# A change to a kernel

A Trainium2 kernel in raw Bass. Each change is traced through the code before it is run; then its result is given, and at the end why.

## The inputs

From the reference program:

~~~python
kernel_name = 'mk_adaln_attn_ffn_d1_seqx_r8_4a5e8a'
~~~

The reference program's inputs, by name, type and shape:

~~~text
x: float32 [32, 32, 256]
cond_2048: float32 [32, 256]
L0_cond_W_ih: float32 [256, 768]
L0_cond_W_hh: float32 [256, 768]
L0_cond_b_ih: float32 [768]
L0_cond_b_hh: float32 [768]
L0_attn_W_delta: float32 [256, 128]
L0_attn_W_dt: float32 [128, 256]
L0_attn_b_dt: float32 [256]
L0_attn_W_B: float32 [256, 16]
L0_attn_W_C: float32 [256, 16]
L0_attn_A_log: float32 [256, 16]
L0_attn_D: float32 [256]
L0_cond2_W_emb: float32 [256, 512]
L0_cond2_b_emb: float32 [512]
L0_cond2_g_norm: float32 [256]
L0_cond2_W_qkv: float32 [256, 768]
L0_cond2_g_q: float32 [16]
L0_cond2_g_k: float32 [16]
L0_cond2_W_out: float32 [256, 256]
L0_ffn_w1: float32 [1024, 256]
L0_ffn_b1: float32 [1024]
L0_ffn_ln_g: float32 [1024]
L0_ffn_ln_b: float32 [1024]
L0_ffn_w2: float32 [256, 1024]
L0_ffn_b2: float32 [256]
~~~

## The kernel

This version passes the check below. Parts that the changes do not touch are left out, as marked.

~~~python
from contextlib import ExitStack
import concourse.bass as bass
from concourse import mybir
F32 = mybir.dt.float32
BF16 = mybir.dt.bfloat16
ALU = mybir.AluOpType
ACT = mybir.ActivationFunctionType
AX = mybir.AxisListType
P = 128
B = 32
T = 32
D = 256
Q = D // P
N = 16
R = 128
TC = 4
NBLK = T // TC
STEP = Q * B
BLK = TC * STEP
W = STEP * N
PAD = TC
# ... lines 22 to 25 left out
TILES = B * T // P
MAGIC = 1.5 * 2.0 ** 23
EPS_Q, EPS_F = 1e-6, 1e-5
# ... lines 29 to 31 left out
def build(nc, t_in, out):
    with ExitStack() as ctx:
# ... lines 34 to 37 left out
        def sem(name):
            return ctx.enter_context(nc.semaphore(name))
        xT = sb("xT", [P, Q, T * B])
        w_ih = sb("w_ih", [P, Q, 3 * D])
        w_hh = sb("w_hh", [P, Q, 4, 3 * STEP])
# ... lines 43 to 46 left out
        w_emb = sb("w_emb", [P, Q, 2 * D])
        w_qkv = sb("w_qkv", [P, Q, 3 * D])
        w_out = sb("w_out", [P, Q, D])
        head_ones = sb("head_ones", [P, P])
        mean_ones = sb("mean_ones", [P, P])
# ... lines 52 to 58 left out
        mod = sb("mod", [P, 2 * Q, B])
        gq = sb("gq", [P, 1])
        gk = sb("gk", [P, 2])
# ... lines 62 to 74 left out
        giT = sb("giT", [P, 4, 512])
        gi = sb("gi", [P, T, 4 * STEP])
        hg = sb("hg", [P, 2, TC, STEP])
        hs = sb("hs", [P, 2, TC, Q, B])
# ... lines 79 to 85 left out
        low = sb("low", [P, TC * B])
        sp_e = sb("sp_e", [P, TC, Q, B])
        sp_l = sb("sp_l", [P, TC, Q, B])
        deltaT = sb("deltaT", [P, TC, Q, B])
        delta_g = sb("delta_g", [P, 2, TC, STEP])
        u_g = sb("u_g", [P, 2, TC, STEP])
        decay = sb("decay", [P, 2, Q, N, 32])
        fed = sb("fed", [P, TC, Q, N, 32])
        kept = sb("kept", [P, Q, N, 32])
# ... lines 95 to 100 stand in the diff
        prep = [banks[:, 2], banks[:, 3]]
        ys = [banks[:, 4], banks[:, 5]]
# ... lines 103 to 122 stand in the diff
        y_int = r3[:, 0:2048].bitcast(BF16).rearrange("p (k c) -> p k c", k=4)
        yiT = r3[:, 2048:4096].bitcast(BF16).rearrange("p (k j c) -> p k j c", k=4, j=FK)
        res = giT[:].rearrange("p k c -> p (k c)").rearrange("p (i c) -> p i c", i=TILES)
        outs = r2[:, 6144:8192].rearrange("p (i c) -> p i c", i=TILES)
        xiT = w_hh[:].rearrange("p q j c -> p (q j c)")[:, 0:T * B].bitcast(BF16).rearrange("p (i q c) -> p i q c", i=TILES, q=Q)
        r4 = state[:].rearrange("p k q n c -> p (k q n c)")
        x_rnd = r4.rearrange("p (i c) -> p i c", i=TILES)
        x_int = w_ih[:].rearrange("p q c -> p (q c)")[:, 0:T * B].bitcast(BF16).rearrange("p (i c) -> p i c", i=TILES)
# ... lines 131 to 144 left out
        read_pool = sem("read_pool")
# ... lines 146 to 175 left out
        read_ready = sem("read_ready")
        y_done = sem("y_done")
        yT_ready = sem("yT_ready")
        x2_ready = sem("x2_ready")
# ... lines 180 to 186 left out
        mod_ready = sem("mod_ready")
        winv_ready = sem("winv_ready")
        wq_done = sem("wq_done")
        small_ready = sem("small_ready")
        x2c_ready = sem("x2c_ready")
        sq_ready = sem("sq_ready")
        ssq_psum = sem("ssq_psum")
        ln_ready = sem("ln_ready")
        rstd_ready = sem("rstd_ready")
# ... lines 196 to 206 stand in the diff
        s_psum = sem("s_psum")
        mx_ready = sem("mx_ready")
        sub_ready = sem("sub_ready")
        exp_ready = sem("exp_ready")
# ... lines 211 to 253 left out
        res_ready = sem("res_ready")
# ... lines 255 to 257 left out
        LOADS_X = [(w_ih, "w_ih"), (cols, "cols")]
        LOADS = [(h_init, "h_init"), (ident, "ident"), (b_hn, "b_hn"), (w_hh, "w_hh"),
                 (w_delta, "w_delta"), (w_bc, "w_bc"), (w_dt, "w_dt"), (a_log, "a_log"), (eye, "eye")]
        LOADS_B = [(w_emb, "w_emb"), (mean_ones, "mean_ones"), (w_out, "w_out"),
                   (w_qkv, "w_qkv"), (head_ones, "head_ones")]
        PROJ = [(g, c0, cn) for c0, cn in ((0, 2 * TC * B), (256, 384), (640, 384)) for g in range(6)]
        AHEAD = 6
        PROJ_BANKS = ys + spare
        SUM_FROM = (0, 0, 3, 8, N)
        def projections(i, s):
            return range(AHEAD + 2 * s, AHEAD + 2 * s + 2) if i == 0 else range(AHEAD + 8 + s, AHEAD + 9 + s)
# ... lines 269 to 274 stand in the diff
            return 4 * (i % 2) if i < HALF else 4
        def hidden_bank(i):
            return 2 if i > HALF and i % 2 else 6
        def wait_normed(engine, i):
# ... lines 279 to 281 left out
        def _(sp):
            sp.dma_start(xT[:, :, 0:256], t_in["xT"][:, :, 0:256]).then_inc(loaded_x, 16)
# ... lines 284 to 287 left out
            sp.dma_start(xT[:, :, 256:], t_in["xT"][:, :, 256:]).then_inc(loaded_xr, 16)
# ... lines 289 to 291 left out
            for tile, name in ((b1_all, "b1"), (ln_g_all, "ln_g"), (ln_b_all, "ln_b"), (b2_all, "b2")):
                sp.dma_start(tile[:], t_in[name].broadcast_to(list(tile.shape))).then_inc(loaded_b, 16)
# ... lines 294 to 297 left out
        B_IH, B_HH, B_DT, D_SKIP, B_EMB, G_NORM, G_Q, G_K, EVEN = 0, 6, 12, 14, 16, 20, 22, 23, 24
        ALL_B = 16 * (len(LOADS_B) + 4)
        @block.tensor
        def _(pe):
            def project(k):
# ... lines 303 to 308 left out
                for q in range(Q):
                    mm = pe.matmul(bank[:, 0:cn], w_ih[:, q, g * P:(g + 1) * P], xT[:, q, c0:c0 + cn],
# ... lines 311 to 317 left out
            def gru(i, par, s):
# ... lines 319 to 326 left out
                for q in range(Q):
                    for j in range(4):
                        mm = pe.matmul(bank[32 * j:32 * j + 32, 0:3 * STEP], prev[:, q, :], w_hh[:, q, j, :],
                                       start=False, stop=(q == Q - 1))
                mm.then_inc(gates_ready, 1)
            def low_rank(i, par):
# ... lines 333 to 336 left out
                for q in range(Q):
                    mm = pe.matmul(bank[:, 384:512], w_delta[:, q, :], hs[:, 1 - par, :, q, :],
                                   start=(q == 0), stop=(q == Q - 1))
                mm.then_inc(low_psum, 1)
            def step_size(i, par):
# ... lines 342 to 344 left out
                for q in range(Q):
                    mm = pe.matmul(bank[:, 128:384].rearrange("p (t q b) -> p t q b", t=TC, q=Q)[:, :, q, :],
                                   w_dt[:, q * P:(q + 1) * P], low[:], start=True, stop=True)
                mm.then_inc(v_psum, 1)
            def sum_states(i, par, s):
                bank = ys[1 - par]
                if s == 1:
                    pe.wait_ge(read_ready, count(i, 1, -1))
                    pe.wait_ge(read_pool, count(i, 3, -3))
                for n in range(SUM_FROM[s], SUM_FROM[s + 1]):
                    mm = pe.matmul(bank[:, 0:BLK], ident[:],
                                   read[:, 1 - par, :, :, n, :].rearrange("p t q c -> p (t q) c"),
                                   start=(n == 0), stop=(n == N - 1))
                if s == TC - 1:
                    mm.then_inc(y_done, 1)
# ... lines 360 to 366 left out
            def modulation():
                pe.wait_ge(loaded_b, ALL_B)
                for c in range(2 * Q):
                    for q in range(Q):
                        pe.matmul(prep[1][:, c * B:(c + 1) * B], w_emb[:, q, c * P:(c + 1) * P], h_init[:, q, :],
                                  start=(q == 0), stop=(q == Q - 1))
                pe.wait_ge(wsum_ready, 4)
                for half in range(2):
# ... lines 375 to 380 stand in the diff
                        gru(i, par, s)
                    if isinstance(i, int) and i < 2:
                        for k in projections(i, s):
                            project(k)
                        if i == 1 and s == 0:
                            modulation()
                    if do_big and s == 0:
                        decay_rates(i, par, 0)
                    if s == 0 and do_prep:
                        if not do_gru:
                            pe.wait_ge(h_ready, T + 1)
                        low_rank(i, par)
                    if do_big and s + 1 < TC:
                        decay_rates(i, par, s + 1)
                    if s == 1 and do_prep:
# ... lines 396 to 401 stand in the diff
            pe.wait_ge(rates_ready, Q)
            with pe.Fori(1, NBLK // 2) as m:
                for par in range(2):
# ... lines 405 to 441 stand in the diff
                for q in range(Q):
                    mm = pe.matmul(banks[:, 4 + i % 2, 0:D], xn[:, q, i * P:(i + 1) * P], w_qkv[:, q, 2 * D:3 * D],
                                   start=(q == 0), stop=(q == Q - 1))
# ... lines 445 to 451 stand in the diff
                    pe.wait_ge(sub_ready, i - 1)
                for half in range(Q):
                    for g in range(4):
                        for r in range(4):
                            c = i * P + 32 * r
                            mm = pe.matmul(banks[32 * r:32 * r + 32, 4 * (i % 2) + g, 64 * half:64 * half + 64],
                                           qT[32 * g:32 * g + 32, half, c:c + 32],
                                           k_split[32 * g:32 * g + 32, half, :, c:c + 32], start=True, stop=True)
                mm.then_inc(s_psum, 1)
            def values(i):
                if i == 0:
                    pe.wait_ge(sub_ready, TILES)
                if 2 <= i <= HALF:
                    pe.wait_ge(zc_ready, i - 1)
                if i == HALF:
                    pe.wait_ge(oT_ready, HALF)
                if i > HALF:
# ... lines 469 to 471 left out
                for half in range(Q):
                    for r in range(4):
                        for g in range(4):
                            f = half * P + 32 * g
                            mm = pe.matmul(banks[32 * g:32 * g + 32, values_bank(i) + r, 64 * half:64 * half + 64],
# ... lines 477 to 479 left out
            def project_out(i):
                pe.wait_ge(oT_ready, i + 1)
                if i >= HALF:
                    pe.wait_ge(zc_ready, i)
                for q in range(Q):
                    mm = pe.matmul(banks[:, z_bank(i), 256:512], oT[:, i % 2, q, :], w_out[:, q, :],
                                   start=(q == 0), stop=(q == Q - 1))
                mm.then_inc(z_psum, 1)
            def turn_x(half):
# ... lines 489 to 492 left out
                for i in range(HALF):
                    for q in range(Q):
                        mm = pe.transpose(at[:, i, q], x_int[:, half * HALF + i, q * P:(q + 1) * P], ident_b[:])
                mm.then_inc(xt_psum, 1)
            def first_layer(i):
                pe.wait_ge(xt_ready, i // HALF + 1)
                if i > HALF + 1:
# ... lines 500 to 503 left out
                for n in range(2):
                    for q in range(Q):
                        mm = pe.matmul(banks[:, bank + n], xiT[:, i, q, :],
                                       w1i[:, q, n * 512:(n + 1) * 512], start=(q == 0), stop=(q == Q - 1))
                mm.then_inc(h_psum, 1)
            for i in range(TILES):
                logits(i)
            for i in range(TILES):
                values(i)
                if i >= 1:
                    project_out(i - 1)
                if i == HALF:
# ... lines 516 to 523 stand in the diff
            def turn_h(i):
                pe.wait_ge(yq2, i + 1)
                if i >= 2:
                    pe.wait_ge(yt_ready, i - 1)
                at = banks[:, i % 2].bitcast(BF16)
                for j in range(FK):
                    mm = pe.transpose(at[:, j * P:(j + 1) * P], y_int[:, i % 4, j * P:(j + 1) * P], ident_b[:])
                mm.then_inc(yt_psum, 1)
            def second_layer(i):
# ... lines 533 to 535 left out
                for j in range(FK):
                    mm = pe.matmul(banks[:, 2 + i % 2, 0:D], yiT[:, i % 4, j, :], w2i[:, j, :],
                                   start=(j == 0), stop=(j == FK - 1))
                mm.then_inc(o_psum, 1)
# ... lines 540 to 545 left out
        def _(act):
            def project(k):
# ... lines 548 to 551 left out
                act.activation(giT[:, k % 4, 0:cn], PROJ_BANKS[k % 4][:, 0:cn], ACT.Identity,
                               bias=b_rzn[:, g:g + 1]).then_inc(gi_sb, 1)
# ... lines 554 to 573 left out
            def exp_decay(i, s):
                for q in range(Q):
# ... lines 576 to 578 left out
                    act.activation(decay[:, s % 2, q].rearrange("p n c -> p (n c)"), spare[q][:], ACT.Exp,
                                   scale=-1.0).then_inc(decay_ready, 1)
            def copy_low(i, par):
                act.wait_ge(low_psum, count(i, 1, 0))
                act.activation(low[:], prep[1 - par][:, 384:512], ACT.Copy).then_inc(low_ready, 1)
                for q in range(Q):
                    to = x2T[:, q, :, bass.ds(i * TC + (PAD - TC), TC)].rearrange("p b t -> p t b")
                    act.activation(to, hs[:, 1 - par, :, q, :], ACT.Copy,
                                   scale=cols[:, D_SKIP + q:D_SKIP + q + 1]).then_inc(dh_ready, 1)
            def soft_exp(i, par):
                act.wait_ge(v_psum, count(i, 1, 0))
                for q in range(Q):
                    act.activation(sp_e[:, :, q, :],
                                   prep[1 - par][:, 128:384].rearrange("p (t q b) -> p t q b", t=TC, q=Q)[:, :, q, :],
                                   ACT.Exp, bias=cols[:, B_DT + q:B_DT + q + 1]).then_inc(spe_ready, 1)
            def soft_log(i, par):
                act.wait_ge(spm_ready, count(i, 1, 0))
                act.activation(sp_l[:], sp_e[:], ACT.Ln, bias=1.0).then_inc(spl_ready, 1)
            def spread_steps(i, par):
                act.wait_ge(delta_ready, count(i, 2, 0))
                if isinstance(i, int) and i == 1:
                    act.wait_ge(zeroed, 2)
# ... lines 601 to 606 stand in the diff
                        gru_rz(i, s)
                        gru_n(i, s)
                    if isinstance(i, int) and i < 2:
                        for k in projections(i, s):
                            project(k)
                    if isinstance(i, int) and i == 0 and s >= 2:
                        weight_sum(2 * s - 4)
                        weight_sum(2 * s - 3)
                    if do_big and s == 0:
                        exp_decay(i, 0)
                    if do_prep and s == 0:
                        copy_low(i, par)
                    if do_big and s + 1 < TC:
                        exp_decay(i, s + 1)
                    if do_prep and s == 1:
                        soft_exp(i, par)
                    if do_prep and s == 2:
# ... lines 624 to 629 stand in the diff
                for par in range(2):
# ... lines 631 to 657 stand in the diff
            for i in range(TILES):
                act.wait_ge(sub_ready, i + 1)
                act.activation(e_all[:, i], e_all[:, i], ACT.Exp).then_inc(exp_ready, 1)
            def even_heads(i):
                act.wait_ge(pv_psum, i + 1)
                o_of = banks[:, values_bank(i):values_bank(i) + 4, 0:128].rearrange("p r (h e c) -> p h e r c", h=Q, e=2)
                if i >= 2:
                    act.wait_ge(z_psum, i - 1)
                for half in range(Q):
                    act.activation(oT[:, i % 2, half].rearrange("p (r c) -> p r c", r=4), o_of[:, half, 0], ACT.Copy,
                                   scale=cols[:, EVEN:EVEN + 1]).then_inc(oe_ready, 1)
            def take_z(i):
                act.wait_ge(z_psum, i + 1)
                act.activation(z_tok[:, i], banks[:, z_bank(i), 256:512], ACT.Copy).then_inc(zc_ready, 1)
# ... lines 672 to 674 left out
                act.activation(unused[:, 0:D], z_tok[:, i], ACT.Square, accum_out=st[:, 0, i:i + 1]).then_inc(zsq_ready, 1)
            def copy_x(half):
                act.wait_ge(xt_psum, half + 1)
                act.activation(xiT[:, half * HALF:(half + 1) * HALF].rearrange("p i q c -> p (i q c)"), banks[:, 5].bitcast(BF16),
                               ACT.Copy).then_inc(xt_ready, 1)
# ... lines 680 to 709 left out
            def scale_round(pair):
                act.wait_ge(ysc_ready, pair + 1)
                act.wait_ge(ymx_ready, 2 * pair + 2)
                for i in (2 * pair, 2 * pair + 1):
                    act.activation(h_act[:, i], h_act[:, i], ACT.Identity, scale=st2[:, 7, i:i + 1],
                                   bias=MAGIC).then_inc(yr_ready, 1)
# ... lines 716 to 724 left out
        def _(dve):
# ... lines 726 to 752 left out
            def gru_end(i, par, s):
# ... lines 754 to 761 left out
                dve.scalar_tensor_tensor(hg[:, par, s], z_h2[:], 0.5, z_n[:],
                                         ALU.mult, ALU.add).then_inc(hg_ready, 1)
# ... lines 764 to 767 left out
            def states_of(par, s, which):
                at = 2 * N * s + N * which
                return bc[:, par, at:at + N].unsqueeze(1).broadcast_to([P, Q, N]).unsqueeze(3).broadcast_to([P, Q, N, 32])
            def feed(i, par, s):
# ... lines 772 to 775 left out
                dve.tensor_tensor(fed[:, s], over_n(u_g[:, par], s), states_of(par, s, 0), ALU.mult).then_inc(fed_ready, 1)
            def keep(i, par, s):
                dve.wait_ge(decay_ready, count(i, Q * TC, Q * s + 2 * Q - 2 * Q * TC))
                dve.wait_ge(state_ready, count(i, TC, s - TC))
                dve.tensor_tensor(kept[:], decay[:, s % 2], state[:, (s + 1) % 2], ALU.mult).then_inc(kept_ready, 1)
            def read_out(i, par, s):
                dve.wait_ge(state_ready, count(i, TC, s + 1 - TC))
                dve.tensor_tensor(read[:, par, s], state[:, s % 2], states_of(par, s, 1), ALU.mult).then_inc(read_ready, 1)
            def turn_y(i, par):
# ... lines 785 to 790 stand in the diff
                dve.tensor_tensor(to, yT[:].rearrange("p t q b -> p (q b) t"), to, ALU.add).then_inc(x2_ready, 1)
            def make_rates():
                dve.wait_ge(a_ready_s, 1)
                for q in range(Q):
                    dve.tensor_tensor(rates[:, q], a_pos[:, q].unsqueeze(2).broadcast_to([P, N, 32]),
                                      eye[:].unsqueeze(1).broadcast_to([P, N, 32]), ALU.mult).then_inc(rates_ready, 1)
            def set_up():
                dve.wait_ge(emb_psum, 1)
                for c in range(2 * Q):
                    dve.tensor_scalar(mod[:, c], prep[1][:, c * B:(c + 1) * B], cols[:, B_EMB + c:B_EMB + c + 1], None,
                                      ALU.add).then_inc(emb_taken, 1)
                dve.tensor_scalar(w_scale[:], prep[1][:, 4 * B:4 * B + 2], 1.0 / F, LEAST, ALU.mult, ALU.max).then_inc(emb_taken, 1)
                dve.wait_ge(emb_taken, 5)
                for q in range(Q):
                    dve.tensor_scalar(mod[:, q], mod[:, q], 1.0, cols[:, G_NORM + q:G_NORM + q + 1], ALU.add,
                                      ALU.mult).then_inc(mod_ready, 1)
                dve.reciprocal(w_inv[:], w_scale[:]).then_inc(winv_ready, 1)
                dve.tensor_copy(ident_b[:], ident[:]).then_inc(small_ready, 1)
                dve.tensor_scalar(gq[:], cols[:, G_Q:G_Q + 1], DH ** -0.5, None, ALU.mult).then_inc(small_ready, 1)
                for e in range(2):
                    dve.tensor_tensor(gk[:, e:e + 1], cols[:, G_K:G_K + 1], cols[:, EVEN + e:EVEN + e + 1], ALU.mult).then_inc(small_ready, 1)
                for q in range(Q):
                    dve.tensor_tensor(w_out[:, q, q * P:(q + 1) * P], w_out[:, q, q * P:(q + 1) * P], ident[:], ALU.add).then_inc(small_ready, 1)
            def quantise_weight(step):
                for w, to in enumerate((w1i[:].rearrange("p q c -> p (q c)"), w2i[:].rearrange("p q c -> p (q c)"))):
                    if step == 0:
                        dve.wait_ge(winv_ready, 1)
                        op = dve.tensor_scalar(w_raw[:, w], w_raw[:, w], w_inv[:, w:w + 1], MAGIC, ALU.mult, ALU.add)
                    elif step == 1:
                        dve.wait_ge(wq_done, w + 1)
                        op = dve.tensor_scalar(w_raw[:, w], w_raw[:, w], -MAGIC, -1.0, ALU.add, ALU.max)
                    else:
# ... lines 823 to 828 stand in the diff
                for s in range(TC):
                    if do_gru:
                        gru_mid(i, par, s)
                    if do_prep and s == 2:
# ... lines 833 to 836 left out
                    if do_prep and s == 3:
                        dve.wait_ge(spl_ready, count(i, 1, 0))
                        for q in range(Q):
                            dve.scalar_tensor_tensor(
                                deltaT[:, :, q, :],
                                prep[1 - par][:, 128:384].rearrange("p (t q b) -> p t q b", t=TC, q=Q)[:, :, q, :],
                                cols[:, B_DT + q:B_DT + q + 1], sp_l[:, :, q, :], ALU.add, ALU.max).then_inc(delta_ready, 1)
                    if do_gru:
                        gru_end(i, par, s)
                    if do_prep and s == 3:
# ... lines 847 to 850 left out
                        dve.tensor_tensor(u_g[:, 1 - par], delta_g[:, 1 - par], hg[:, 1 - par], ALU.mult).then_inc(ug_ready, 1)
                    if isinstance(i, int) and i < 2:
                        for k in projections(i, s):
                            project(k)
                    if isinstance(i, int) and i == 0 and s == 3:
                        make_rates()
                    if isinstance(i, int) and i == 1:
# ... lines 858 to 863 left out
                    if do_prep and s == 0:
                        dve.wait_ge(low_ready, count(i, 1, 0))
                        if not (isinstance(i, int) and i < 2):
                            dve.wait_ge(read_pool, count(i, 3, -3))
# ... lines 868 to 873 stand in the diff
            body(1, 1, True, True, False, False)
            dve.wait_ge(wq_done, 6)
            with dve.Fori(1, NBLK // 2) as m:
                for par in range(2):
# ... lines 878 to 913 stand in the diff
                dve.tensor_reduce(mx[:, i].rearrange("p (g h) -> p g h", g=4), s_of, AX.X, ALU.max).then_inc(mx_ready, 1)
                dve.wait_ge(mx_ready, i + 1)
                dve.tensor_tensor(e_all[:, i].rearrange("p (g h c) -> p g h c", g=4, c=32), s_of,
                                  mx[:, i].rearrange("p (g h) -> p g h", g=4).unsqueeze(3).broadcast_to([P, 4, 4, 32]),
                                  ALU.subtract).then_inc(sub_ready, 1)
            def invert_sums(i):
                dve.wait_ge(exp_ready, i + 1)
                dve.tensor_reduce(den[:, i], e_all[:, i].rearrange("p (h c) -> p h c", c=32), AX.X, ALU.add).then_inc(den_ready, 1)
# ... lines 922 to 947 left out
            def x_scales(half):
# ... lines 949 to 960 left out
                dve.scalar_tensor_tensor(st[:, 7, at], st[:, 5, at], 127.0, st[:, 3, at], ALU.mult, ALU.mult).then_inc(xs, 1)
            def quantise_x(half):
                dve.wait_ge(xs, 5 * half + 5)
                tiles = range(half * HALF, (half + 1) * HALF)
                for i in tiles:
                    dve.tensor_scalar(x_rnd[:, i], z_tok[:, i], st[:, 7, i:i + 1], MAGIC, ALU.mult, ALU.add).then_inc(xr1, 1)
                dve.wait_ge(xr1, tiles[-1] + 1)
                dve.tensor_scalar(x_int[:, tiles[0]:tiles[-1] + 1], x_rnd[:, tiles[0]:tiles[-1] + 1], -MAGIC, None,
                                  ALU.add).then_inc(xr2, 1)
            def scale_back(i):
                dve.wait_ge(h_psum, i + 1)
                bank = hidden_bank(i)
                dve.scalar_tensor_tensor(h_act[:, i], banks[:, bank:bank + 2].rearrange("p k c -> p (k c)"), st[:, 6, i:i + 1],
                                         b1_all[:], ALU.mult, ALU.add).then_inc(hb_ready, 1)
            for i in range(TILES):
# ... lines 976 to 979 left out
                    largest_z(i - 1)
                if i == HALF:
                    x_scales(0)
                    quantise_x(0)
# ... lines 984 to 992 stand in the diff
                tiles = range(half * TILES // 2, (half + 1) * TILES // 2)
                for i in tiles:
                    dve.wait_ge(gelu_ready, i + 1)
# ... lines 996 to 1001 left out
                dve.tensor_scalar(st2[:, 0, tiles[0]:tiles[-1] + 1], mv[:, tiles[0]:tiles[-1] + 1, 1], EPS_F, None,
                                  ALU.add).then_inc(var_ready, 1)
            def normalise_for_pool(half):
                dve.wait_ge(rv_ready, half + 1)
                for i in POOL_TILES[half]:
                    dve.tensor_scalar(h_act[:, i], h_act[:, i], mv[:, i, 0:1], st2[:, 1, i:i + 1], ALU.subtract,
                                      ALU.mult).then_inc(xh_ready, 1)
            def normalise(half):
                for k, i in enumerate(DVE_TILES[half]):
                    dve.scalar_tensor_tensor(h_act[:, i], h_act[:, i], mv[:, i, 0:1], ln_g_all[:], ALU.subtract,
                                             ALU.mult).then_inc(yg_ready, 1)
                for k, i in enumerate(DVE_TILES[half]):
                    dve.wait_ge(yg_ready, 2 * half + k + 1)
                    dve.scalar_tensor_tensor(h_act[:, i], h_act[:, i], st2[:, 1, i:i + 1], ln_b_all[:], ALU.mult,
                                             ALU.add).then_inc(yd_ready, 1)
# ... lines 1017 to 1055 left out
        def _(pool):
# ... lines 1057 to 1071 left out
            def add_fed(i, par, s):
                pool.wait_ge(kept_ready, count(i, TC, s + 3 - 2 * TC))
                pool.wait_ge(fed_ready, count(i, TC, s + 1 - 2 * TC))
                if s == 2:
                    pool.wait_ge(read_ready, count(i, 1, 0))
                pool.tensor_tensor(state[:, s % 2], kept[:], fed[:, s], ALU.add).then_inc(state_ready, 1)
            def read_out(i, par, s):
# ... lines 1079 to 1081 left out
                c = bc[:, par, 2 * N * s + N:2 * N * s + 2 * N].unsqueeze(1).broadcast_to([P, Q, N])
                pool.tensor_tensor(read[:, par, s], state[:, s % 2], c.unsqueeze(3).broadcast_to([P, Q, N, 32]),
                                   ALU.mult).then_inc(read_pool, 1)
            def body(i, par):
                add_fed(i, par, 0)
                add_fed(i, par, 1)
                read_out(i, par, 1)
                add_fed(i, par, 2)
                read_out(i, par, 2)
                add_fed(i, par, 3)
                read_out(i, par, 3)
            with pool.Fori(1, NBLK // 2) as m:
                for par in range(2):
# ... lines 1095 to 1104 stand in the diff
                pool.tensor_tensor(e_of, e_of, den[:, i].unsqueeze(2).broadcast_to([P, HEADS, 32]), ALU.mult).then_inc(p_ready, 1)
            for half in range(2):
                at = slice(half * HALF, (half + 1) * HALF)
                pool.wait_ge(zms_ready, half + 1)
# ... lines 1109 to 1116 left out
            def gain_and_bias(n):
                i = (POOL_TILES[0] + POOL_TILES[1])[n]
                pool.wait_ge(xh_ready, n + 1)
                pool.tensor_tensor(h_act[:, i], h_act[:, i], ln_g_all[:], ALU.mult).then_inc(pg_ready, 1)
                pool.wait_ge(pg_ready, n + 1)
                pool.tensor_tensor(h_act[:, i], h_act[:, i], ln_b_all[:], ALU.add).then_inc(yp_ready, 1)
# ... lines 1123 to 1166 left out
~~~

## The check

Each version is built for the chip and then run in the instruction-level simulator with its race detector on. The run must end, and the outputs must be finite and agree with the reference within bounds. A version can fail by a data race, a semaphore race, a deadlock, NaN or inf, wrong values, a read of memory that it has not written, or a refusal by the build. The simulator fills memory that was never written with NaN and refuses most reads of bytes that still belong to an earlier tile.

## Change 1, to the kernel above

~~~diff
--- before.py
+++ after.py
@@ -95,6 +95,7 @@
         state = sb("state", [P, 2, Q, N, 32])
         read = sb("read", [P, 2, TC, Q, N, 32])
         yT = sb("yT", [P, TC, Q, B])
+        y_last = u_g[:, 0]
         x2T = sb("x2T", [P, Q, B, PAD + T])
         banks = pb("banks", [P, 8, 512])
         gates = [banks[:, 0], banks[:, 1]]
@@ -103,20 +104,22 @@
         spare = [banks[:, 6], banks[:, 7]]
         w_raw = fed[:].rearrange("p t q n c -> p (t q n c)").rearrange("p (w c) -> p w c", w=2)
         unused_abs = kept[:].rearrange("p q n c -> p (q n c)")
-        x2 = decay[:].rearrange("p k q n c -> p (k q n c)").rearrange("p (q c) -> p q c", q=Q)
+        x2 = giT[:].rearrange("p k c -> p (k c)").rearrange("p (q c) -> p q c", q=Q)
         r1 = gi[:].rearrange("p t c -> p (t c)")
-        sq = r1[:, 0:2048].rearrange("p (q c) -> p q c", q=Q)
-        rstd = r1[:, 2048:3072]
+        xn = r1[:, 0:2048].rearrange("p (q c) -> p q c", q=Q)
+        qT = r1[:, 2048:4096].rearrange("p (q c) -> p q c", q=Q)
+        k_split = r1[:, 4096:8192].rearrange("p (q e c) -> p q e c", q=Q, e=2)
+        sq = w_emb[:]
+        rstd = w_ih[:].rearrange("p q c -> p (q c)")[:, 0:512]
+        w_hh_flat = w_hh[:].rearrange("p q j c -> p (q j c)")
+        rs = [w_hh_flat[:, 0:512], w_hh_flat[:, 512:1024], w_hh_flat[:, 1024:1536],
+              w_ih[:].rearrange("p q c -> p (q c)")[:, 512:1024]]
         v_tok = decay[:].rearrange("p k q n c -> p (k q n c)").rearrange("p (i c) -> p i c", i=TILES)
         h_act = r1.rearrange("p (i c) -> p i c", i=TILES)
         r2 = read[:].rearrange("p k t q n c -> p (k t q n c)")
-        k_split = r2[:, 0:4096].rearrange("p (q e c) -> p q e c", q=Q, e=2)
-        qT = r2[:, 4096:6144].rearrange("p (q c) -> p q c", q=Q)
-        xn = r2[:, 6144:8192].rearrange("p (q c) -> p q c", q=Q)
         oT = r2[:, 1024:1536].rearrange("p (k q c) -> p k q c", k=2, q=Q)
         pT = r2[:, 6144:8192].rearrange("p (k c) -> p k c", k=4)
         r3 = fed[:].rearrange("p t q n c -> p (t q n c)")
-        rs = r3[:, 0:2048].rearrange("p (q c) -> p q c", q=Q)
         e_all = r3.rearrange("p (i c) -> p i c", i=TILES)
         z_tok = steps[:].rearrange("p k t q c -> p (k t q c)").rearrange("p (i c) -> p i c", i=TILES)
         unused = r2[:, 0:F]
@@ -196,11 +199,13 @@
         xm_ready = sem("xm_ready")
         xr_ready = sem("xr_ready")
         xn_ready = sem("xn_ready")
-        qk_psum = sem("qk_psum")
-        qksq_ready = sem("qksq_ready")
-        qkss_psum = sem("qkss_psum")
-        qkln_ready = sem("qkln_ready")
-        qkrs_ready = sem("qkrs_ready")
+        raw_psum = sem("raw_psum")
+        ucp_ready = sem("ucp_ready")
+        usq_ready = sem("usq_ready")
+        ums_psum = sem("ums_psum")
+        uln_ready = sem("uln_ready")
+        urs_ready = sem("urs_ready")
+        ylast_ready = sem("ylast_ready")
         qk_ready = sem("qk_ready")
         v_psum2 = sem("v_psum2")
         v_ready = sem("v_ready")
@@ -269,6 +274,15 @@
         DVE_TILES = ((0, 1), (4, 5))
         POOL_TILES = ((2, 3), (6, 7))
         HALF = TILES // 2
+        CHUNKS = ((0, 16), (16, 24), (24, T))
+        UNITS = 2 * Q
+        def of_chunk(tile, c):
+            return tile.rearrange("p (b t) -> p b t", b=B)[:, :, CHUNKS[c][0]:CHUNKS[c][1]]
+        def packed(tile, c):
+            t0, t1 = CHUNKS[c]
+            return tile[:, 0:(t1 - t0) * B].rearrange("p (b t) -> p b t", b=B)
+        def unit_out(u):
+            return qT[:, u] if u < Q else k_split[:, u - Q, 0]
         def values_bank(i):
             return 4 * (i % 2) if i < HALF else 0
         def z_bank(i):
@@ -375,6 +389,37 @@
                     mm = pe.matmul(prep[1][:, 4 * B:4 * B + 2], mean_ones[:], w_sum[:, half], start=(half == 0),
                                    stop=(half == 1))
                 mm.then_inc(emb_psum, 1)
+            def mean_squares(c):
+                pe.wait_ge(sq_ready, Q * (c + 1))
+                if c > 0:
+                    pe.wait_ge(uln_ready, UNITS * c)
+                for q in range(Q):
+                    mm = pe.matmul(packed(banks[:, 0], c), mean_ones[:], packed(sq[:, q], c), start=(q == 0), stop=(q == Q - 1))
+                mm.then_inc(ssq_psum, 1)
+            def raw_unit(c, u):
+                if u == 0:
+                    pe.wait_ge(xn_ready, Q * (c + 1))
+                if UNITS * c + u >= 2:
+                    pe.wait_ge(usq_ready, UNITS * c + u - 1)
+                for q in range(Q):
+                    mm = pe.matmul(packed(banks[:, 1 + u % 2], c), w_qkv[:, q, u * P:(u + 1) * P], of_chunk(xn[:, q], c),
+                                   start=(q == 0), stop=(q == Q - 1))
+                mm.then_inc(raw_psum, 1)
+            def unit_squares(c, u):
+                pe.wait_ge(usq_ready, UNITS * c + u + 1)
+                if u == 0:
+                    pe.wait_ge(ln_ready, c + 1)
+                else:
+                    pe.wait_ge(uln_ready, UNITS * c + u)
+                pe.matmul(packed(banks[:, 0], c), head_ones[:], packed(sq[:, u % 2], c), start=True, stop=True).then_inc(ums_psum, 1)
+            def units(c, part):
+                if part == 0:
+                    raw_unit(c, 0)
+                    raw_unit(c, 1)
+                for u in ((), (0, 1), (2, 3))[part]:
+                    unit_squares(c, u)
+                    if u + 2 < UNITS:
+                        raw_unit(c, u + 2)
             def body(i, par, do_gru, do_prep, do_big, do_y):
                 for s in range(TC):
                     if do_gru:
@@ -396,6 +441,15 @@
                         step_size(i, par)
                     if do_y and s > 0:
                         sum_states(i, par, s)
+                    if isinstance(i, int) and i == NBLK and s == 1:
+                        mean_squares(0)
+                    if isinstance(i, int) and i == NBLK and s == 3:
+                        units(0, 0)
+                    if isinstance(i, int) and i == NBLK + 1:
+                        if s < 2:
+                            units(0, s + 1)
+                        if s == 3:
+                            mean_squares(1)
             body(0, 0, True, False, False, False)
             body(1, 1, True, True, False, False)
             pe.wait_ge(gi_g, len(PROJ))
@@ -405,37 +459,17 @@
                     body(m * 2 + par, par, True, True, True, True)
             body(NBLK, 0, False, True, True, True)
             body(NBLK + 1, 1, False, False, True, True)
-            body(NBLK + 2, 0, False, False, False, True)
-            for n in range(2):
-                for q in range(Q):
-                    pe.wait_ge(sq_ready, Q)
-                    mm = pe.matmul(banks[:, n], mean_ones[:], sq[:, q, n * 512:(n + 1) * 512],
-                                   start=(q == 0), stop=(q == Q - 1))
-                mm.then_inc(ssq_psum, 1)
+            for part in range(3):
+                units(1, part)
+            mean_squares(2)
             for i in range(TILES):
                 for q in range(Q):
                     at = (i % 2) * D + q * P
                     mm = pe.transpose(banks[:, 4 + i // 2, at:at + P], x2[:, q, i * P:(i + 1) * P], ident[:])
                 mm.then_inc(rt_psum, 1)
-            pe.wait_ge(xn_ready, Q)
-            for c in range(2):
-                if c == 1:
-                    pe.wait_ge(qk_ready, 2)
-                for half in range(Q):
-                    for n in range(2):
-                        for q in range(Q):
-                            mm = pe.matmul(banks[:, 2 * half + n], w_qkv[:, q, (2 * c + half) * P:(2 * c + half + 1) * P],
-                                           xn[:, q, n * 512:(n + 1) * 512], start=(q == 0), stop=(q == Q - 1))
-                    mm.then_inc(qk_psum, 1)
-                if c == 0:
-                    pe.wait_ge(res_ready, 2)
-                for half in range(Q):
-                    pe.wait_ge(qksq_ready, 2 * c + half + 1)
-                    for n in range(2):
-                        mm = pe.matmul(banks[:, 4 + 2 * half + n], head_ones[:], sq[:, half, n * 512:(n + 1) * 512],
-                                       start=True, stop=True)
-                    mm.then_inc(qkss_psum, 1)
-            pe.wait_ge(qkln_ready, 4)
+            for part in range(3):
+                units(2, part)
+            pe.wait_ge(res_ready, 2)
             for i in range(TILES):
                 if i >= 2:
                     pe.wait_ge(v_ready, i - 1)
@@ -445,7 +479,7 @@
                 mm.then_inc(v_psum2, 1)
             def logits(i):
                 if i == 0:
-                    pe.wait_ge(qk_ready, 6)
+                    pe.wait_ge(qk_ready, 6 * len(CHUNKS))
                 elif i == 1:
                     pe.wait_ge(v_ready, TILES)
                 else:
@@ -516,8 +550,8 @@
                     turn_x(0)
                 if i > HALF:
                     first_layer(i - HALF - 1)
+            project_out(TILES - 1)
             first_layer(HALF - 1)
-            project_out(TILES - 1)
             turn_x(1)
             for i in range(HALF, TILES):
                 first_layer(i)
@@ -601,6 +635,42 @@
                 for j in range(4):
                     act.activation(steps[32 * j:32 * j + 32, 1 - par, :, :, 32 * j:32 * j + 32].rearrange("p t q b -> p (t q) b"),
                                    deltaT[32 * j:32 * j + 32].rearrange("p t q b -> p (t q) b"), ACT.Copy).then_inc(steps_ready, 1)
+            def squares(c):
+                for q in range(Q):
+                    act.wait_ge(x2c_ready, Q * c + q + 1)
+                    if c > 0:
+                        act.wait_ge(ums_psum, UNITS * c)
+                    act.activation(packed(sq[:, q], c), of_chunk(x2[:, q], c), ACT.Square).then_inc(sq_ready, 1)
+            def inverse_rms(c):
+                act.wait_ge(ssq_psum, c + 1)
+                if c > 0:
+                    act.wait_ge(xr_ready, Q * c)
+                act.activation(packed(rstd, c), packed(banks[:, 0], c), ACT.Ln, bias=EPS_Q).then_inc(ln_ready, 1)
+                act.wait_ge(ln_ready, c + 1)
+                act.activation(packed(rstd, c), packed(rstd, c), ACT.Exp, scale=-0.5).then_inc(rstd_ready, 1)
+            def take_unit(c, u):
+                act.wait_ge(raw_psum, UNITS * c + u + 1)
+                act.activation(of_chunk(unit_out(u), c), packed(banks[:, 1 + u % 2], c), ACT.Copy).then_inc(ucp_ready, 1)
+                if u >= 2:
+                    act.wait_ge(ums_psum, UNITS * c + u - 1)
+                act.activation(packed(sq[:, u % 2], c), packed(banks[:, 1 + u % 2], c), ACT.Square).then_inc(usq_ready, 1)
+            def unit_log(c, u):
+                act.wait_ge(ums_psum, UNITS * c + u + 1)
+                if c > 0 and u == 0:
+                    act.wait_ge(qk_ready, 6 * c)
+                act.activation(packed(rs[u], c), packed(banks[:, 0], c), ACT.Ln, bias=EPS_Q).then_inc(uln_ready, 1)
+            def units(c, part):
+                if part == 0:
+                    take_unit(c, 0)
+                    take_unit(c, 1)
+                for u in ((), (0, 1), (2, 3))[part]:
+                    unit_log(c, u)
+                    if u + 2 < UNITS:
+                        take_unit(c, u + 2)
+                if part == 2:
+                    for u in range(UNITS):
+                        act.wait_ge(uln_ready, UNITS * c + u + 1)
+                        act.activation(packed(rs[u], c), packed(rs[u], c), ACT.Exp, scale=-0.5).then_inc(urs_ready, 1)
             def body(i, par, do_gru, do_prep, do_big):
                 for s in range(TC):
                     if do_gru:
@@ -624,6 +694,17 @@
                         soft_log(i, par)
                     if do_prep and s == 3:
                         spread_steps(i, par)
+                    if isinstance(i, int) and i == NBLK and s == 0:
+                        squares(0)
+                    if isinstance(i, int) and i == NBLK and s == 2:
+                        inverse_rms(0)
+                    if isinstance(i, int) and i == NBLK and s == 3:
+                        units(0, 0)
+                    if isinstance(i, int) and i == NBLK + 1 and s < 2:
+                        units(0, s + 1)
+                    if isinstance(i, int) and i == NBLK + 1 and s == 3:
+                        squares(1)
+                        inverse_rms(1)
             body(0, 0, True, False, False)
             body(1, 1, True, True, False)
             with act.Fori(1, NBLK // 2) as m:
@@ -631,27 +712,12 @@
                     body(m * 2 + par, par, True, True, True)
             body(NBLK, 0, False, True, True)
             body(NBLK + 1, 1, False, False, True)
-            for q in range(Q):
-                act.wait_ge(x2c_ready, q + 1)
-                act.activation(sq[:, q], x2[:, q], ACT.Square).then_inc(sq_ready, 1)
-            act.wait_ge(ssq_psum, 2)
-            act.activation(rstd, banks[:, 0:2].rearrange("p k c -> p (k c)"), ACT.Ln, bias=EPS_Q).then_inc(ln_ready, 1)
-            act.wait_ge(ln_ready, 1)
-            act.activation(rstd, rstd, ACT.Exp, scale=-0.5).then_inc(rstd_ready, 1)
-            for c in range(2):
-                for half in range(Q):
-                    act.wait_ge(qk_psum, 2 * c + half + 1)
-                    act.activation(sq[:, half], banks[:, 2 * half:2 * half + 2].rearrange("p k c -> p (k c)"),
-                                   ACT.Square).then_inc(qksq_ready, 1)
-                if c == 1:
-                    act.wait_ge(qk_ready, 2)
-                for half in range(Q):
-                    act.wait_ge(qkss_psum, 2 * c + half + 1)
-                    act.activation(rs[:, half], banks[:, 4 + 2 * half:6 + 2 * half].rearrange("p k c -> p (k c)"),
-                                   ACT.Ln, bias=EPS_Q).then_inc(qkln_ready, 1)
-                for half in range(Q):
-                    act.wait_ge(qkln_ready, 2 * c + half + 1)
-                    act.activation(rs[:, half], rs[:, half], ACT.Exp, scale=-0.5).then_inc(qkrs_ready, 1)
+            for part in range(3):
+                units(1, part)
+            squares(2)
+            inverse_rms(2)
+            for part in range(3):
+                units(2, part)
             for i in range(TILES):
                 act.wait_ge(v_psum2, i + 1)
                 act.activation(v_tok[:, i], banks[:, 4 + i % 2, 0:D], ACT.Copy).then_inc(v_ready, 1)
@@ -785,6 +851,8 @@
                 dve.wait_ge(y_done, count(i, 1, -1))
                 dve.wait_ge(x2_ready, count(i, 1, -1))
                 dve.transpose(yT[:].rearrange("p t q b -> p (t q b)"), ys[1 - par][:, 0:BLK]).then_inc(yT_ready, 1)
+                add_y(i)
+            def add_y(i):
                 dve.wait_ge(yT_ready, count(i, 1, -1))
                 dve.wait_ge(dh_ready, count(i, 2, -4))
                 to = x2T[:, :, :, bass.ds(i * TC + (PAD - 3 * TC), TC)].rearrange("p q b t -> p (q b) t")
@@ -823,6 +891,53 @@
                         dve.wait_ge(wq_done, w + 3)
                         op = dve.tensor_scalar(to, w_raw[:, w], 1.0, None, ALU.min)
                     op.then_inc(wq_done, 1)
+            def sum_last(s):
+                if s == 0:
+                    dve.wait_ge(read_ready, NBLK + 1)
+                else:
+                    dve.wait_ge(read_pool, (NBLK + 1) * 3 - 3 + s)
+                dve.tensor_reduce(y_last[:, s].rearrange("p (q c) -> p q c", q=Q), read[:, 1, s].rearrange("p q n c -> p q c n"),
+                                  AX.X, ALU.add).then_inc(ylast_ready, 1)
+            def add_block_output(i):
+                dve.wait_ge(ylast_ready, TC)
+                dve.wait_ge(x2_ready, i - 1)
+                dve.transpose(yT[:].rearrange("p t q b -> p (t q b)"), y_last[:].rearrange("p t c -> p (t c)")).then_inc(yT_ready, 1)
+                add_y(i)
+            def take_x2(c):
+                dve.wait_ge(x2_ready, CHUNKS[c][1] // TC + 2)
+                if c == 0:
+                    dve.wait_ge(mod_ready, Q)
+                t0, t1 = CHUNKS[c]
+                for q in range(Q):
+                    dve.tensor_tensor(of_chunk(x2[:, q], c), x2T[:, q, :, PAD + t0:PAD + t1],
+                                      xT[:, q].rearrange("p (t b) -> p b t", b=B)[:, :, t0:t1], ALU.add).then_inc(x2c_ready, 1)
+                for q in range(Q):
+                    dve.wait_ge(x2c_ready, Q * c + q + 1)
+                    dve.tensor_tensor(of_chunk(xn[:, q], c), of_chunk(x2[:, q], c),
+                                      mod[:, q].unsqueeze(2).broadcast_to([P, B, t1 - t0]), ALU.mult).then_inc(xm_ready, 1)
+            def norm_and_shift(c):
+                t0, t1 = CHUNKS[c]
+                dve.wait_ge(rstd_ready, c + 1)
+                for q in range(Q):
+                    dve.wait_ge(xm_ready, Q * c + q + 1)
+                    dve.tensor_tensor(of_chunk(xn[:, q], c), of_chunk(xn[:, q], c), packed(rstd, c), ALU.mult).then_inc(xr_ready, 1)
+                for q in range(Q):
+                    dve.wait_ge(xr_ready, Q * c + q + 1)
+                    dve.tensor_tensor(of_chunk(xn[:, q], c), of_chunk(xn[:, q], c),
+                                      mod[:, Q + q].unsqueeze(2).broadcast_to([P, B, t1 - t0]), ALU.add).then_inc(xn_ready, 1)
+            def finish_units(c):
+                if c == 0:
+                    dve.wait_ge(small_ready, 6)
+                for u in range(UNITS):
+                    dve.wait_ge(urs_ready, UNITS * c + u + 1)
+                    raw = of_chunk(unit_out(u), c)
+                    if u < Q:
+                        dve.scalar_tensor_tensor(raw, raw, gq[:, 0:1], packed(rs[u], c), ALU.mult, ALU.mult).then_inc(qk_ready, 1)
+                    else:
+                        dve.scalar_tensor_tensor(of_chunk(k_split[:, u - Q, 1], c), raw, gk[:, 1:2], packed(rs[u], c),
+                                                 ALU.mult, ALU.mult).then_inc(qk_ready, 1)
+                        dve.wait_ge(qk_ready, 6 * c + 2 * u - 1)
+                        dve.scalar_tensor_tensor(raw, raw, gk[:, 0:1], packed(rs[u], c), ALU.mult, ALU.mult).then_inc(qk_ready, 1)
             def body(i, par, do_gru, do_prep, do_big, do_y):
                 if do_big:
                     feed(i, par, 0)
@@ -868,6 +983,20 @@
                         dve.transpose(bc[:, 1 - par], prep[1 - par][:, 0:TC * 2 * N]).then_inc(bc_ready, 1)
                     if do_big and s == 1:
                         read_out(i, par, 0)
+                    if isinstance(i, int) and i == NBLK and s == 0:
+                        take_x2(0)
+                    if isinstance(i, int) and i == NBLK and s == 3:
+                        norm_and_shift(0)
+                    if isinstance(i, int) and i == NBLK + 1 and s == 0:
+                        take_x2(1)
+                    if isinstance(i, int) and i == NBLK + 1 and s == 2:
+                        finish_units(0)
+                        sum_last(0)
+                        sum_last(1)
+                    if isinstance(i, int) and i == NBLK + 1 and s == 3:
+                        sum_last(2)
+                        norm_and_shift(1)
+                        sum_last(3)
                 if do_y:
                     turn_y(i, par)
             body(0, 0, True, False, False, False)
@@ -878,36 +1007,15 @@
                     body(m * 2 + par, par, True, True, True, True)
             body(NBLK, 0, False, True, True, True)
             body(NBLK + 1, 1, False, False, True, True)
-            body(NBLK + 2, 0, False, False, False, True)
-            dve.wait_ge(x2_ready, NBLK + 2)
-            for q in range(Q):
-                dve.tensor_tensor(x2[:, q].rearrange("p (b t) -> p b t", b=B), x2T[:, q, :, PAD:],
-                                  xT[:, q].rearrange("p (t b) -> p b t", b=B), ALU.add).then_inc(x2c_ready, 1)
+            add_block_output(NBLK + 2)
+            take_x2(2)
+            norm_and_shift(2)
+            finish_units(1)
             dve.wait_ge(rt_psum, TILES)
             for h in range(2):
                 dve.tensor_tensor(res[:, 4 * h:4 * h + 4], banks[:, 4 + 2 * h:6 + 2 * h].rearrange("p k (i c) -> p (k i) c", c=D),
                                   b2_all[:].unsqueeze(1).broadcast_to([P, 4, D]), ALU.add).then_inc(res_ready, 1)
-            for q in range(Q):
-                dve.wait_ge(xm_ready, q + 1)
-                dve.wait_ge(rstd_ready, 1)
-                dve.tensor_tensor(xn[:, q], xn[:, q], rstd, ALU.mult).then_inc(xr_ready, 1)
-            for q in range(Q):
-                dve.wait_ge(xr_ready, q + 1)
-                shift = mod[:, Q + q].unsqueeze(2).broadcast_to([P, B, T])
-                dve.tensor_tensor(xn[:, q].rearrange("p (b t) -> p b t", b=B), xn[:, q].rearrange("p (b t) -> p b t", b=B),
-                                  shift, ALU.add).then_inc(xn_ready, 1)
-            dve.wait_ge(small_ready, 6)
-            for c in range(2):
-                for half in range(Q):
-                    src = banks[:, 2 * half:2 * half + 2].rearrange("p k c -> p (k c)")
-                    dve.wait_ge(qkrs_ready, 2 * c + half + 1)
-                    dve.wait_ge(qksq_ready, 2 * c + 2)
-                    if c == 0:
-                        dve.scalar_tensor_tensor(qT[:, half], src, gq[:, 0:1], rs[:, half], ALU.mult, ALU.mult).then_inc(qk_ready, 1)
-                    else:
-                        for e in range(2):
-                            dve.scalar_tensor_tensor(k_split[:, half, e], src, gk[:, e:e + 1], rs[:, half], ALU.mult,
-                                                     ALU.mult).then_inc(qk_ready, 1)
+            finish_units(2)
             def less_max(i):
                 s_of = banks[:, 4 * (i % 2):4 * (i % 2) + 4, 0:128].rearrange("p g (h c) -> p g h c", c=32)
                 dve.wait_ge(s_psum, i + 1)
@@ -984,9 +1092,9 @@
                 if i > HALF:
                     scale_back(i - HALF - 1)
             largest_z(TILES - 1)
-            scale_back(HALF - 1)
             x_scales(1)
             quantise_x(1)
+            scale_back(HALF - 1)
             def two(k, pair):
                 return st2[:, k, 2 * pair:2 * pair + 2]
             def moments(half):
@@ -1095,10 +1203,6 @@
                     body(m * 2 + par, par)
             body(NBLK, 0)
             body(NBLK + 1, 1)
-            for q in range(Q):
-                pool.wait_ge(x2c_ready, q + 1)
-                pool.tensor_tensor(xn[:, q].rearrange("p (b t) -> p b t", b=B), x2[:, q].rearrange("p (b t) -> p b t", b=B),
-                                   mod[:, q].unsqueeze(2).broadcast_to([P, B, T]), ALU.mult).then_inc(xm_ready, 1)
             for i in range(TILES):
                 pool.wait_ge(inv_ready, i + 1)
                 e_of = e_all[:, i].rearrange("p (h c) -> p h c", c=32)
~~~

### Trace

1. The hunks, in order.
 - Aliases: `y_last = u_g[:, 0]`; `x2` moves from `decay` to `giT`; `xn`, `qT`, `k_split` move into `gi` (`r1`); `sq` becomes `w_emb`; `rstd` and `rs` become pieces of `w_ih` and `w_hh`.
 - Semaphores: five `qk*` ones leave, seven arrive (`raw_psum`, `ucp_ready`, `usq_ready`, `ums_psum`, `uln_ready`, `urs_ready`, `ylast_ready`).
 - Helpers: `CHUNKS` of 16, 8 and 8 time steps, `UNITS` = 4.
 - PE: `mean_squares`, `raw_unit`, `unit_squares` on banks 0, 1, 2, placed inside blocks 8 and 9; the tail is rewritten and `body(NBLK + 2)` goes; `project_out(7)` goes before `first_layer(3)`.
 - ACT: `squares`, `inverse_rms`, `take_unit`, `unit_log`, placed likewise.
 - DVE: `sum_last`, `add_block_output`, `take_x2`, `norm_and_shift`, `finish_units`; `scale_back(3)` goes after `quantise_x(1)`.
 - Pool: the `xm` multiply leaves for DVE.

2. Sizes. `gi` is 32*4*64 = 8192 columns, exactly 2048 + 2048 + 4096. `giT` is 2048, as is `x2`. `w_emb[:, q]` is 512, the widest `packed` chunk (16*32). `w_hh` is 2*4*192 = 1536, three `rs` pieces. `w_ih` is 1536 and 0:1024 is used. A matmul output of 512 fp32 fills one bank. No SBUF buffer is added.

3. Are the new homes dead when first written? `w_emb` is read by `modulation()` in block 1; `squares(0)` follows `x2c_ready`, which follows `mod_ready` and therefore `emb_psum`. `giT` and `gi` are first written by `take_x2(0)` in block 8, after DVE finished block 7's GRU, while the projections ended earlier (`pe.wait_ge(gi_g, len(PROJ))`). `w_hh` and `w_ih` are written by ACT only after `ums_psum` or `ssq_psum`, from PE instructions behind the last GRU; the Trainium skill's tensor engine page says MATMULs start and complete in program order. These close.

4. `u_g[:, 0]`: block 7 writes it (`1 - par` = 0) and `feed` of block 8 reads it. Block 8 writes `u_g[:, 1]`, which block 9 reads. `sum_last` starts in block 9 at s = 2, so half 0 is free.

5. Semaphore values for the last block. `add_fed` waits for `read_ready` at count(i, 1, 0) and `turn_y` waits for `x2_ready` at count(i, 1, -1); with the first large block at i = 2, both fit one early increment. Then `read_ready` reaches 9 in block 9, matching `NBLK + 1`. PE's `count(i, 3, -3)` gives 24 `read_pool` increments before block 9, so `24 + s` picks pool readouts 1, 2 and 3. The early increments themselves are in unprinted lines.
 - `add_y(10)` waits for `yT_ready` 9: eight from blocks 2 to 9 and one from `add_block_output`. `dh_ready` 16 equals two times eight `copy_low` calls. Its target starts at 40 + 4 - 12 = 32, the last four of 36 columns.

6. Does `take_x2` read finished columns? `turn_y(i)` writes time block i - 3 and brings `x2_ready` to i. Chunk 0 needs block 3, hence 6 = 16/4 + 2; chunk 1 needs 8, available after `turn_y(8)`; chunk 2 needs 10, after `add_block_output(10)`. `copy_low(8)` concurrently writes columns 32 to 35, outside chunk 0's 4 to 19.

7. Does the replacement sum equal the old one? The old matmul summed `read` over n into (t q) c. `sum_last(s)` reduces `read[:, 1, s]`, rearranged as q c n, into the same order. The transpose waits for `ylast_ready` 4 and the previous `x2_ready`, so `y_last` is complete and `yT` free.

8. PSUM in blocks 8 and 9. Block 8 prepares in `prep[1]`, bank 3. Bank 2 was last used by block 7, and `raw_unit(0, 0)`, which precedes the bank 2 use, waits for `xn_ready` 2, issued after DVE's reads of it. Banks 0 and 1 held gates, gone after block 7.
 - Bank 0 sequence: `mean_squares(c)` waits for `uln_ready` 4c; `unit_squares(c, 0)` waits for `ln_ready` c + 1; later units wait for the preceding log. Each PE overwrite follows ACT's read.
 - Banks 1 and 2: unit index 2 waits for `usq_ready` 1, index 4 for 3, index 11 for 10, always the same bank's previous square. The copy of that bank precedes the square; the skill's PSUM page calls ScalarE's queue strict FIFO.

9. `sq`, `rstd` and `rs` reuse. `take_unit(c, 2)` waits for `ums_psum` 4c + 1, the reader of slot 0; unit 3 for 4c + 2. Units 0 and 1 follow `raw_psum`, behind `mean_squares` on PE. `squares(c)` waits for `ums_psum` 4c. `inverse_rms(c)` waits for `xr_ready` 2c. `unit_log(c, 0)` waits for `qk_ready` 6c, covering all four `rs` pieces.

10. Deadlock over the new order? Block 8: DVE `take_x2(0)`, ACT `squares(0)`, PE `mean_squares(0)` at s = 1, ACT `inverse_rms(0)` at s = 2, DVE `norm_and_shift(0)` at s = 3, then PE and ACT `units(0, 0)`. PE's `step_size` precedes `mean_squares(0)`, so `soft_exp` is fed; `spread_steps` needs `delta_ready`, which precedes the norm on DVE.
 - Block 9: PE runs squares 0, raw 2, squares 1, raw 3; ACT runs log 0, take 2, log 1, take 3. Squares 1 needs only `usq_ready` 2 and `uln_ready` 1. `sum_last(2)` and `sum_last(3)` need the pool; the block's `keep` lines sit in unprinted lines before the insertion.
 - Tail: DVE runs take 2, norm 2, finish 1. Norm 2 needs PE `mean_squares(2)`, after `units(1)`, whose ACT side needs only `qk_ready` 6 from block 9. `units(2)` needs `qk_ready` 12 from finish 1. No cycle appears.

11. Row transposes into banks 4 to 7 follow `mean_squares(2)`, whose `sq_ready` 6 derives from `x2c_ready` 6, after `turn_y(9)` read bank 4. `res` overwrites `x2` only after `rt_psum` 8, and ACT's reads were before that through `sq_ready`. `pe.wait_ge(res_ready, 2)` protects banks 4 and 5 before the values matmul.

12. `finish_units` counts: 1, 2, then 3, 4, 5, 6. The inner wait for u = 2 is 3 and for u = 3 is 5, so slot 1 is written before raw slot 0 is overwritten. Logits wait for 18 = 6*3. Finish 1 may run beside ACT's chunk 2 copy into `qT`, but the t ranges 16:24 and 24:32 share no bytes.

13. The late swap. PE issues `project_out(7)`, bank 4, before `first_layer(3)`, banks 6 and 7. DVE's matching order is `largest_z(7)`, scales, quantise, `scale_back(3)`. `first_layer(4)` and DVE's later `scale_back(4)` still follow index 3. ACT's order between the second half's scales and the first GELUs is unprinted, so nothing is claimed about a cycle there. `h_act` overwrites `xn`, `qT`, `k_split` only after `h_psum`, behind all logits and values projections.

14. No printed fault survives. The riskiest access is bank 0, shared by two kinds of sums; `pe.wait_ge(uln_ready, UNITS * c + u)` and the `ln_ready` wait close it. The residual doubt is the swap against ACT's unprinted order. The forecast is a pass.

Verdict before the run: it passes the check (chance of passing: 78 in 100).

### Result

The version passed the check.

## Why change 1 passed

A near version deadlocked:

~~~text
DeadlockException: Deadlock detected!
simulate(): machine quiescent with 12 timeline(s) still parked — deadlock:
  Core 0: DVE waits for an instruction of its own.
  The program has branches, so an instruction said to be still to come may never run.
  Core 0: DVE is stuck at I-2888 (TensorTensor, kernel.py:912): x2_ready (Sem141) is 8 and must be >= 9. DVE I-2944 (TensorTensor, kernel.py:859) would add 1, but comes 32 instructions after this wait, on the same engine; 1 more instruction would add to it.
[cut]
~~~

From that version to this one:

~~~diff
--- before.py
+++ after.py
@@ -905,5 +905,5 @@
                 add_y(i)
             def take_x2(c):
-                dve.wait_ge(x2_ready, CHUNKS[c][1] // TC + 3)
+                dve.wait_ge(x2_ready, CHUNKS[c][1] // TC + 2)
                 if c == 0:
                     dve.wait_ge(mod_ready, Q)
~~~

The deciding new wait is `take_x2`'s `dve.wait_ge(x2_ready, CHUNKS[c][1] // TC + 2)`, because the DVE queue that runs it also issues the increments it waits for. `add_y(i)` writes time block i - 3, and its increment brings `x2_ready` to i. The three waits ask for 6, 8 and 10.

Chunk 0 is taken in block 8, with 7 already issued by `turn_y(7)`. Chunk 1 is taken at s = 0 of block 9, when `turn_y(8)` has given exactly 8 and time block 5 is complete. Chunk 2 follows `add_block_output(10)`, which gives 10. Too small a number would let chunk 1 read an unfinished block; a number above what DVE has issued by that point can never be met.

The near version's `+ 3` asks for 7, 9 and 11. The first is met. The second is the message's stop: `x2_ready` "is 8 and must be >= 9", and the adding instruction I-2944 "comes 32 instructions after this wait, on the same engine". It is likely the `add_y` of `turn_y(9)`, at the end of that block's body. The third could not be met either, since the count ends at 10; no run reached it.

The deciding rule comes from the code's order and the message: an engine cannot wait for its own later instruction. The Trainium skill's PSUM page agrees that VectorE's queue is strict FIFO.

On a chip. No chip run of this version is shown, and a pass in the simulator leaves that open.

The trace in hindsight. The forecast was right. Step 6 decided it: it recounted the waits as 6, 8 and 10 and matched the first to time block 3, the second to `turn_y(8)` and the third to `add_block_output(10)`. The message's value of 8 in block 9 confirms its count, including the early increment that step 5 took from unprinted lines.

Step 10 rested partly on unprinted lines for the pool's progress, and step 13 left open ACT's unprinted order around `scale_back(3)`. The passing run shows no deadlock in either place. The trace named no fault.

To carry over. When work is moved into an earlier block of the same engine's stream, recount each moved wait against the increments that engine has issued by that point, and against the last increment that makes the data complete.
